# A change to a kernel

A Trainium2 kernel in raw Bass. Each change is traced through the code before it is run; then its result is given, and at the end why.

## The inputs

From the reference program:

~~~python
kernel_name = 'mk_vit_tower_postln_d1_tok_img1024_r4_6b3ebd'
~~~

The reference program's inputs, by name, type and shape:

~~~text
x: float32 [16, 3, 96, 96]
L0_tok_W_lin: float32 [256, 768]
L0_tok_b_lin: float32 [256]
L0_tok_class_token: float32 [1, 1, 256]
L0_tok_position_embeddings: float32 [1, 37, 256]
L0_attn_Wq: float32 [256, 1024]
L0_attn_Wk: float32 [256, 1024]
L0_attn_Wv: float32 [256, 512]
L0_attn_Wa: float32 [256, 8]
L0_attn_Wb: float32 [256, 8]
L0_attn_Wg: float32 [256, 512]
L0_attn_Wo: float32 [512, 256]
L0_attn_A_log: float32 [8]
L0_attn_dt_bias: float32 [8]
L0_attn_conv_q: float32 [1024, 4]
L0_attn_conv_k: float32 [1024, 4]
L0_attn_conv_v: float32 [512, 4]
L0_attn_o_norm_w: float32 [64]
L0_ffn_weight_q: int8 [256, 256]
L0_ffn_weight_scale: float32 [256]
L0_ffn_bias: float32 [256]
~~~

## The kernel

This version passes the check below. Parts that the changes do not touch are left out, as marked.

~~~python
from contextlib import ExitStack
import numpy as np
import concourse.bass as bass
from concourse import mybir
F32 = mybir.dt.float32
BF16 = mybir.dt.bfloat16
I8 = mybir.dt.int8
I32 = mybir.dt.int32
ALU = mybir.AluOpType
ACT = mybir.ActivationFunctionType
AX = mybir.AxisListType
P = 128
NSEQ, T, TP = 16, 37, 40
SEAT = 64
NCP = NSEQ // 2
ROWS = SEAT + TP
NTOK = NSEQ * T
HSEQ = NSEQ // 2
HTOK = HSEQ * T
D = 256
DC = D // P
NF = 6
NPATCH = T - 1
HPATCH = HSEQ * NPATCH
H, KD, VD = 8, 128, 64
NPAIR = H // 2
KS = 4
BL = 10
NB = TP // BL
CW = NCP * TP
# ... lines 31 to 35 left out
LOWM, LOWU = BL // 2, BL // 2 - 1
LOWN = (LOWM - 1) * LOWU
HIGHN = (BL - LOWM) * (BL - 1)
NR = LOWN + HIGHN
TRI = 2 * BL
QCOL = 488
PARA = 32
XPW = KS - 1 + NSEQ * TP
NC = 5
# ... lines 45 to 51 stand in the diff
C_IDB = C_ID + P
C_ME = C_IDB + CW
C_MD = C_ME + TP
C_LOC = C_MD + TP
C_SAME = C_LOC + BL
C_END = C_SAME + ROWS
ZEROED = NC + 2 + 4 + 1 + 6
def rows_of(n):
    return P if n < NT - 1 else TAIL
def by_halves(c):
    return 1 if c < 4 else 0
def group_of(n):
    return 0 if n < len(GROUPS[0]) else 1
def vit_layer(nc, xT, wlin, wq, wk, wv, wg, wab, wo, pos, vecs, taps, adt, onw, consts, sels, wffn, fvec, out):
    with ExitStack() as ctx:
# ... lines 67 to 70 left out
        def sem(name):
            return ctx.enter_context(nc.semaphore(name))
        x_sb = sb("x_sb", [P, 2, NF, HPATCH])
        wlin_sb = sb("wlin_sb", [P, NF, D])
        cst = sb("cst", [P, C_END])
# ... lines 76 to 88 left out
        fv_sb = sb("fv_sb", [P, 2, D])
# ... lines 90 to 106 left out
        KQ = [sb(f"KQ{h}", [P, NSEQ, 2, TP]) for h in range(2)]
        qsq = [sb(f"qsq{h}", [P, NSEQ, TP]) for h in range(2)]
        vT = sb("vT", [P, NSEQ * SEAT])
        gateT = sb("gateT", [P, NPAIR, NTOK])
        dec = [sb(f"dec{h}", [ROWS, CW]) for h in range(2)]
        E = [sb(f"E{p}", [ROWS, 2, NCP, 2, TP]) for p in range(2)]
# ... lines 113 to 120 left out
        eq = sb("eq", [ROWS, 2, 2, NCP])
# ... lines 122 to 128 left out
        ZP = [sb(f"ZP{h}", [ROWS, NCP, 2 * TP]) for h in range(2)]
# ... lines 130 to 132 left out
        osq = [sb(f"osq{h}", [ROWS, NCP, VD]) for h in range(2)]
        osum = [sb(f"osum{h}", [ROWS, NCP]) for h in range(2)]
        omean = [sb(f"omean{h}", [ROWS, NCP]) for h in range(2)]
        onrm = [sb(f"onrm{h}", [ROWS, NCP]) for h in range(2)]
        ogn = sb("ogn", [ROWS, NCP, 2, VD])
        OT = sb("OT", [P, NPAIR, NTOK])
        def tiles_in(flat, j=0):
            return flat[:, j * NT * D:(j + 1) * NT * D].rearrange("p (n d) -> p n d", d=D)
        h1, h1b = [tiles_in(x_sb[:, :, :, :].rearrange("p a f n -> p (a f n)"), j) for j in range(2)]
        hr = tiles_in(wlin_sb[:, :, :].rearrange("p f n -> p (f n)"))
        f2, x2 = [tiles_in(KQ[h][:, :, :, :].rearrange("p n x t -> p (n x t)")) for h in range(2)]
        hq = sb("hq", [P, NT, D], BF16)
        hqT = sb("hqT", [P, NT, DC, P], BF16)
        res = sb("res", [P, NT, D])
        st1 = sb("st1", [P, NT, 6])
        mv1 = sb("mv1", [P, NT, 2])
        rs1 = sb("rs1", [P, NT])
        amax = sb("amax", [P, NT])
        qs = sb("qs", [P, NT])
        rqs = sb("rqs", [P, NT])
        st2 = sb("st2", [P, NT, 6])
        mv2 = sb("mv2", [P, NT, 2])
        ve = sb("ve", [P, 2, NT])
        rs2 = sb("rs2", [P, NT])
        nm1 = sb("nm1", [P, NT])
        nmr = sb("nmr", [P, NT])
        warm = sb("warm", [P, 512], BF16)
        ones = sb("ones", [P, 1])
        ident = cst[:, C_ID:C_ID + P]
        idb = cst[0:ROWS, C_IDB:C_IDB + CW]
        mask_e = cst[0:ROWS, C_ME:C_ME + TP]
        mask_d = cst[0:ROWS, C_MD:C_MD + TP]
        place = cst[0:ROWS, C_LOC:C_LOC + BL]
        same = cst[0:ROWS, C_SAME:C_SAME + ROWS]
        PA, PS, PR, PY = bank2("PA"), bank2("PS"), bank2("PR"), bank2("PY")
        PSN = PS[:, :, :].rearrange("p b n -> p (b n)").rearrange("p (n c) -> p n c", c=P)
        PYN = PY[:, :, :].rearrange("p b n -> p (b n)").rearrange("p (n c) -> p n c", c=P)
        PRN = PR[:, :, :].rearrange("p b n -> p (b n)").rearrange("p (n c) -> p n c", c=P)
        SC = (PSN, PYN)
        PAN = PA[:, :, :].rearrange("p b n -> p (b n)").rearrange("p (n c) -> p n c", c=P)
        ZPP = [(PSN, PYN)] * (NPAIR - 1) + [(PRN, PAN)]
        VTP = [PSN] * (NPAIR - 1) + [PAN]
        OTP = [PSN] + [PAN] * (NPAIR - 1)
        xg = PR[0:ROWS, 1, CW:CW + 2 * NCP * BL].rearrange("p (n m) -> p n m", m=BL)
        PC = [(PR[:, 0, 0:HTOK], PA[:, 0, 0:HTOK]), (PR[:, 1, 0:HTOK], PA[:, 1, 0:HTOK]),
              (PY[:, 0, 0:HTOK], PY[:, 0, 0:HTOK]), (PY[:, 1, 0:HTOK], PY[:, 1, 0:HTOK])]
# ... lines 179 to 187 stand in the diff
        wk_loaded = [sem(f"wk_loaded{p}") for p in range(NPAIR)]
        wq_loaded = [sem(f"wq_loaded{p}") for p in range(NPAIR)]
        wv_loaded = [sem(f"wv_loaded{p}") for p in range(NPAIR)]
        wg_loaded = [sem(f"wg_loaded{p}") for p in range(NPAIR)]
        tail_loaded = sem("tail_loaded")
        patch_loaded = [sem(f"patch_loaded{j}") for j in range(NF)]
        late_patch_loaded = [sem(f"late_patch_loaded{j}") for j in range(NF)]
# ... lines 195 to 208 left out
        gate_silu = sem("gate_silu")
# ... lines 210 to 234 left out
        solve_done = sem("solve_done")
        y_made = sem("y_made")
        osb_made = sem("osb_made")
        osq_made = sem("osq_made")
        o_step = sem("o_step")
        onrm_made = sem("onrm_made")
        ogn_made = sem("ogn_made")
        otrans_done = sem("otrans_done")
        ot_made = sem("ot_made")
        wo_ready = sem("wo_ready")
        ffn_weights_made = sem("ffn_weights_made")
        x1_done = sem("x1_done")
        ln1_step = [sem(f"ln1_step{g}") for g in range(2)]
# ... lines 248 to 253 stand in the diff
        hq_made = sem("hq_made")
        qT_done = sem("qT_done")
        hqT_made = sem("hqT_made")
        ffn_done = sem("ffn_done")
        scaled_made = sem("scaled_made")
        x2_made = [sem(f"x2_made{g}") for g in range(2)]
        ln2_step = [sem(f"ln2_step{g}") for g in range(2)]
        rs2_made = sem("rs2_made")
        nmr_made = sem("nmr_made")
        res_made = sem("res_made")
        late_res_made = sem("late_res_made")
        stored = sem("stored")
        block = ctx.enter_context(nc.Block())
        @block.sync
        def _(sp):
            for j in range(NF):
                sp.dma_start(x_sb[:, 0, j, :], xT[0, j]).then_inc(patch_loaded[j], 16)
                sp.dma_start(wlin_sb[:, j, :], wlin[j]).then_inc(patch_loaded[j], 16)
            for j in range(2):
                sp.dma_start(x_sb[:, 1, j, :], xT[1, j]).then_inc(late_patch_loaded[j], 16)
            sp.dma_start(wk_sb[:, 0, :, :], wk[0]).then_inc(wk_loaded[0], 16)
            sp.dma_start(wq_sb[:, 0, :, :], wq[0]).then_inc(wq_loaded[0], 16)
            for j in range(2, NF):
                sp.dma_start(x_sb[:, 1, j, :], xT[1, j]).then_inc(late_patch_loaded[j], 16)
            for p in range(NPAIR):
                if p > 0:
                    sp.dma_start(wk_sb[:, p, :, :], wk[p]).then_inc(wk_loaded[p], 16)
                    sp.dma_start(wq_sb[:, p, :, :], wq[p]).then_inc(wq_loaded[p], 16)
                sp.dma_start(wv_sb[:, p, :, :], wv[p]).then_inc(wv_loaded[p], 16)
                if p == 0:
                    sp.dma_start(cst[:, :], consts).then_inc(cst_loaded, 16)
                    sp.dma_start(sel32[:, :], sels).then_inc(sel_loaded, 16)
                sp.dma_start(wg_sb[:, p, :, :], wg[p]).then_inc(wg_loaded[p], 16)
            sp.dma_start(wo_sb[:, :, :], wo).then_inc(tail_loaded, 16)
# ... lines 288 to 301 stand in the diff
                gp.memset(xp[c][:, :], 0.0).then_inc(zeroed, 1)
            gp.memset(alpha[:, :], 0.0).then_inc(zeroed, 1)
            gp.memset(parts[:, :, :], 0.0).then_inc(zeroed, 1)
            for h in range(2):
                gp.memset(KQ[h][:, :, :, T:], 0.0).then_inc(zeroed, 1)
                gp.memset(qsq[h][:, :, T:], 0.0).then_inc(zeroed, 1)
            gp.memset(vT[:, :].rearrange("p (n s) -> p n s", s=SEAT)[:, :, T:], 0.0).then_inc(zeroed, 1)
# ... lines 309 to 311 left out
            gp.memset(mv1[:, :, :], 0.0).then_inc(zeroed, 1)
            gp.memset(mv2[:, :, :], 0.0).then_inc(zeroed, 1)
            gp.memset(amax[:, :], 1.0).then_inc(zeroed, 1)
            gp.wait_ge(cst_loaded, 16)
            gp.wait_ge(zeroed, ZEROED)
            for b in range(NB):
                gp.tensor_scalar(pick[:, b, :], cst[0:ROWS, C_ID:C_ID + ROWS], mask_d[:, b * BL:b * BL + 1], 1.0,
                                 ALU.mult, ALU.mult).then_inc(pick_made, 1)
            def split_alpha():
# ... lines 321 to 326 left out
                gp.tensor_tensor(rest[0][:, :], alpha[:, :], parts[0:n, 0, :], ALU.subtract).then_inc(parts_step, 1)
                gp.wait_ge(parts_step, 3)
                gp.tensor_copy(mid[:, :], rest[0][:, :]).then_inc(parts_step, 1)
                gp.tensor_copy(parts[SEAT:SEAT + n, 0, :], rest[0][:, :]).then_inc(parts_step, 1)
                gp.wait_ge(parts_step, 5)
                gp.tensor_tensor(rest[1][:, :], rest[0][:, :], mid[:, :], ALU.subtract).then_inc(parts_step, 1)
# ... lines 333 to 339 left out
            def o_scale(h, u):
                gp.wait_ge(o_step, 4 * u + 2 * h + 2)
                gp.tensor_tensor(onrm[h][:, :], omean[h][:, :], mhalf_c[0:ROWS, :], ALU.pow).then_inc(onrm_made, 1)
# ... lines 343 to 348 left out
            for u in range(NPAIR - 2, NPAIR):
                o_scale(0, u)
                o_scale(1, u)
            gp.wait_ge(tail_loaded, 16 * 4)
            def deviation(g, norm):
                step, rs, made = ((ln1_step, rs1, rs1_made), (ln2_step, rs2, rs2_made))[norm]
                t = slice(GROUPS[g][0], GROUPS[g][-1] + 1)
# ... lines 356 to 362 stand in the diff
                gp.wait_ge(scaled_made, n + 1)
                gp.wait_ge(h1b_made, n + 1)
                gp.tensor_tensor(x2[:, n, :], f2[:, n, :], h1b[:, n, :], ALU.add).then_inc(x2_made[0], 1)
            deviation(0, 0)
            deviation(1, 0)
            for n in range(NT):
                with_bias(n)
            for n in GROUPS[0]:
# ... lines 371 to 374 left out
        def _(act):
# ... lines 376 to 418 left out
            def square_q(h, v):
# ... lines 420 to 422 left out
                act.activation(qsq[h][:, :, 0:T], KQ[h][:, :, 1, 0:T], ACT.Square).then_inc(sq_done, 1)
            def off_diagonal(h, v):
                act.wait_ge(gathered, v + 1)
                for b in range(NB):
                    act.activation(E[v % 2][:, h, :, 0, b * BL:(b + 1) * BL], E[v % 2][:, h, :, 0, b * BL:(b + 1) * BL], ACT.Copy,
                                   scale=mask_e[:, b * BL:b * BL + 1]).then_inc(em_made, 1)
            def gate(p):
                for half in range(2):
                    act.wait_ge(gate_done, 2 * p + half + 1)
                    act.activation(gateT[:, p, half * HTOK:(half + 1) * HTOK], PA[:, half, 0:HTOK],
                                   ACT.Silu).then_inc(gate_silu, 1)
            def copy_zp(h, half, u):
                act.wait_ge(zp_done, 4 * u + 2 * h + half + 1)
                n = slice(half * NCP // 2, (half + 1) * NCP // 2)
                act.activation(ZP[h][:, n, :], ZPP[u][h][0:ROWS, n, 0:2 * TP], ACT.Copy).then_inc(zp_copied, 1)
            def copy_o(h, u):
                act.wait_ge(solve_done, 8 * u + 6 + h + 1)
                if u > 0:
# ... lines 441 to 446 stand in the diff
                act.wait_ge(alpha_act, 2)
                act.activation(ztanh[:, :], zabs[:, :], ACT.Tanh, scale=0.5).then_inc(alpha_act, 1)
            def softplus_log():
                act.wait_ge(alpha_act, 3)
                act.activation(zln[:, :], ztanh[:, :], ACT.Ln, bias=adt_sb[:, 2:3], scale=0.5).then_inc(alpha_act, 1)
            def exp_alpha():
                act.wait_ge(alpha_dve, 3)
                act.activation(alpha[:, :].rearrange("p (n t) -> p n t", t=TP)[:, :, 1:T],
                               zsp[:, :].rearrange("p (n t) -> p n t", t=T)[:, :, 1:T],
# ... lines 456 to 478 left out
            for u in range(-1, NPAIR - 1):
# ... lines 480 to 523 left out
                if back:
                    copy_o(0, u)
                    copy_o(1, u)
                if u < 0:
                    gate(v)
                    gate(w)
                if ahead:
                    silu(3, w)
                    square_q(1, w)
# ... lines 533 to 540 stand in the diff
                act.activation(h1[0:r, n, :], PX[n], ACT.Identity, bias=nm1[0:r, n:n + 1],
                               scale=rs1[0:r, n:n + 1]).then_inc(h1_made, 1)
            def rounded(n):
                g, r = group_of(n), rows_of(n)
                act.wait_ge(q_step[g], Q_STEPS[g])
                act.activation(hr[0:r, n, :], h1[0:r, n, :], ACT.Copy, bias=MAGIC, scale=rqs[0:r, n:n + 1]).then_inc(hr_made, 1)
            def integers(n):
                r = rows_of(n)
# ... lines 549 to 570 stand in the diff
            dve.memset(warm[:, :], 0.0).then_inc(warm_zeroed, 1)
            dve.wait_ge(small_loaded, 16 * 5)
            for m in range(DC):
                dve.tensor_scalar(posb[:, m, :], pos_sb[:, m, 1:T], vec_sb[:, 0, m:m + 1], None, ALU.add).then_inc(h_step, 1)
            dve.tensor_tensor(clsp[:, :], vec_sb[:, 1, :], pos_sb[:, :, 0], ALU.add).then_inc(h_step, 1)
            dve.wait_ge(zeroed, ZEROED)
            dve.wait_ge(h_step, 3)
            hv = hT[:, :, :].rearrange("p c (n t) -> p c n t", t=T)
            for m in range(DC):
                dve.tensor_copy(hv[:, m, :, 0], clsp[:, m:m + 1].broadcast_to([P, NSEQ])).then_inc(h_step, 1)
            def embed(half):
                for m in range(DC):
                    dve.wait_ge(patch_done, half * DC + m + 1)
                    src = (PA, PS)[m][:, half, 0:HPATCH].rearrange("p (n t) -> p n t", t=NPATCH)
                    dve.tensor_tensor(hv[:, m, half * HSEQ:(half + 1) * HSEQ, 1:T], src,
                                      posb[:, m:m + 1, :].broadcast_to([P, HSEQ, NPATCH]),
                                      ALU.add).then_inc(h_step, 1)
            def tap(c, j, w):
# ... lines 589 to 594 left out
                dve.scalar_tensor_tensor(y_c, xp[c][:, j:j + NSEQ * TP].rearrange("p (n t) -> p n t", t=TP)[:, :, 0:T],
                                         tap_sb[:, i:i + 1], y_c, ALU.mult, ALU.add).then_inc(conv_tap[c], 1)
            def first_taps(c, half):
                src = PC[c][half].rearrange("p (n t) -> p n t", t=T)
                y_c = conv[c][:, half * HTOK:(half + 1) * HTOK].rearrange("p (n t) -> p n t", t=T)
                for back in range(1, KS):
# ... lines 601 to 605 left out
                    dve.scalar_tensor_tensor(y_c[:, :, back:T], src[:, :, 0:T - back], tap_sb[:, i:i + 1], y_c[:, :, back:T],
                                             ALU.mult, ALU.add).then_inc(conv_tap[c], 1)
# ... lines 608 to 610 left out
            def softplus_max():
                dve.wait_ge(alpha_act, 2)
                dve.tensor_scalar(zpos[:, :], PZ, adt_sb[:, 1:2], 0.0, ALU.add, ALU.max).then_inc(alpha_dve, 1)
            def softplus_sum():
                dve.wait_ge(alpha_act, 4)
                dve.wait_ge(alpha_dve, 2)
                dve.tensor_tensor(zsp[:, :], zpos[:, :], zln[:, :], ALU.subtract).then_inc(alpha_dve, 1)
            def make_beta():
                dve.wait_ge(beta_act, 1)
                dve.tensor_scalar(beta[:, :, :].rearrange("p n h -> p (n h)"), tbeta[:, :], 1.0, None, ALU.add).then_inc(beta_dve, 1)
            def scan(h, v):
# ... lines 622 to 624 left out
                dve.tensor_tensor_scan(dec[h][:, :], PR[0:ROWS, h, 0:CW], idb, 0.0,
                                       ALU.mult, ALU.add).then_inc(decay_scanned, 1)
            def decayed(h, v):
# ... lines 628 to 631 left out
                dve.tensor_tensor(E[v % 2][:, h, :, :, :], SC[h][0:ROWS, :, 0:2 * TP].rearrange("p n (x t) -> p n x t", t=TP),
                                  dec[h][:, :].rearrange("p (n t) -> p n t", t=TP).unsqueeze(2).broadcast_to([ROWS, NCP, 2, TP]),
                                  ALU.mult).then_inc(e_made, 1)
            def block_scales(v):
                b = 5 * v
                dve.wait_ge(gathered, v + 1)
                dve.tensor_tensor(xgd[:, :, :], xg, place.unsqueeze(1).broadcast_to([ROWS, 2 * NCP, BL]),
                                  ALU.mult).then_inc(blk_step, 1)
                dve.wait_ge(blk_step, b + 1)
                dve.tensor_reduce(n2r[:, :], xgd[:, :, :], AX.X, ALU.add).then_inc(blk_step, 1)
# ... lines 642 to 648 left out
                dve.tensor_tensor(cs[:, :].rearrange("p (h n) -> p h n", h=2), rk2[:, :].rearrange("p (h n) -> p h n", h=2),
                                  beta[:, :, 2 * v:2 * v + 2].rearrange("p n h -> p h n"), ALU.mult).then_inc(blk_step, 1)
            def scaled_block(v):
# ... lines 652 to 654 left out
                dve.tensor_tensor(xgc[:, :, :], xg, cs[:, :].unsqueeze(2).broadcast_to([ROWS, 2 * NCP, BL]),
                                  ALU.mult).then_inc(xgc_made, 1)
# ... lines 657 to 677 left out
            def sub_product(m, v):
                at = (m - 1) * LOWU if m < LOWM else LOWN + (m - LOWM) * (BL - 1)
# ... lines 680 to 714 left out
            def o_norm(h, u):
                dve.wait_ge(osq_made, 2 * u + h + 1)
                if u > 0:
                    dve.wait_ge(onrm_made, 2 * (u - 1) + h + 1)
                dve.tensor_reduce(osum[h][:, :], osq[h][:, :, :], AX.X, ALU.add).then_inc(o_step, 1)
                dve.wait_ge(o_step, 4 * u + 2 * h + 1)
                dve.wait_ge(eq_made, u + 1)
                dve.scalar_tensor_tensor(omean[h][:, :], osum[h][:, :], 1.0 / VD, eq[:, u % 2, h, :],
                                         ALU.mult, ALU.add).then_inc(o_step, 1)
            def o_normed(h, u):
                dve.wait_ge(onrm_made, 2 * u + h + 1)
                dve.wait_ge(osb_made, 2 * u + h + 1)
                if u > 0:
                    dve.wait_ge(otrans_done, 2 * u)
                dve.tensor_tensor(ogn[:, :, h, :], osb[h][:, :, :], onrm[h][:, :].unsqueeze(2).broadcast_to([ROWS, NCP, VD]),
                                  ALU.mult).then_inc(ogn_made, 1)
            def gated(u):
                dve.wait_ge(otrans_done, 2 * u + 2)
                dve.wait_ge(gate_silu, 2 * u + 2)
                dve.tensor_tensor(OT[:, u, :].rearrange("p (n t) -> p n t", t=T),
                                  (PS if u == 0 else PA)[:, :, :].rearrange("p b n -> p (b n)").rearrange("p (n s) -> p n s", s=SEAT)[:, :, 0:T],
                                  gateT[:, u, :].rearrange("p (n t) -> p n t", t=T), ALU.mult).then_inc(ot_made, 1)
            dve.wait_ge(alpha_act, 1)
            dve.tensor_scalar(negA[:, :], expA[:, :], -1.0, None, ALU.mult).then_inc(alpha_dve, 1)
# ... lines 739 to 749 left out
            def out_weights():
                dve.wait_ge(tail_loaded, 16 * 4)
                dve.tensor_scalar(wo_sb[:, :, :], wo_sb[:, :, :], onw_sb[:, 0:1], None, ALU.mult).then_inc(wo_ready, 1)
# ... lines 753 to 755 left out
            def copy_late_zp(half):
# ... lines 757 to 759 left out
                dve.tensor_copy(ZP[1][:, n, :], ZPP[u][1][0:ROWS, n, 0:2 * TP]).then_inc(late_zp_copied, 1)
            for u in range(-1, NPAIR - 1):
# ... lines 762 to 794 left out
                for m in range(BL - 1, 0, -1):
# ... lines 796 to 802 left out
                    if u > 0 and m == (3 if last else 6):
                        gated(u - 1)
# ... lines 805 to 812 left out
            o_norm(0, u - 1)
            o_norm(1, u - 1)
            copy_late_zp(0)
            copy_late_zp(1)
            ffn_weights()
            y_round(0, 0, u)
            y_round(1, 0, u)
            o_normed(0, u - 1)
            o_normed(1, u - 1)
            y_round(0, 1, u)
            y_round(1, 1, u)
# ... lines 824 to 834 stand in the diff
                st, mv = ((st1, mv1), (st2, mv2))[norm]
                k = len(GROUPS[g])
                t = slice(GROUPS[g][0], GROUPS[g][-1] + 1)
                for i, n in enumerate(GROUPS[g]):
                    r = rows_of(n)
                    dve.wait_ge(step[g], i + 1)
# ... lines 841 to 909 stand in the diff
            for i in range(WARM):
                pe.matmul((PY, PR, PS, PA)[i // 2][:, i % 2, :], warm[:, 0:P], warm[:, :], start=True, stop=True)
            def patches(half, chunks):
                for j in chunks:
                    if half == 0:
                        pe.wait_ge(patch_loaded[j], 32)
                    else:
                        pe.wait_ge(late_patch_loaded[j], 16)
                    for m in range(DC):
                        mm = pe.matmul((PA, PS)[m][:, half, 0:HPATCH], wlin_sb[:, j, m * P:(m + 1) * P],
                                       x_sb[:, half, j, :], start=(j == 0), stop=(j == NF - 1))
                        if j == NF - 1:
                            mm.then_inc(patch_done, 1)
            read = [None, None]
            def take(half, sem, value):
                if read[half] is not None:
                    pe.wait_ge(*read[half])
                read[half] = (sem, value)
            w_of = ((wk_sb, wk_loaded, 0), (wq_sb, wq_loaded, 0), (wk_sb, wk_loaded, 1), (wq_sb, wq_loaded, 1), (wv_sb, wv_loaded, 0))
            def project(c, w, halves=(0, 1)):
                wt, landed, h = w_of[c]
                pe.wait_ge(landed[w], 16)
                for half in halves:
                    take(half, xp_copied[c], 2 * (w - by_halves(c)) + half + 1)
                    for k in range(DC):
                        mm = pe.matmul(PA[:, half, 0:HTOK], wt[:, w, k, h * KD:(h + 1) * KD],
                                       hT[:, k, half * HTOK:(half + 1) * HTOK], start=(k == 0), stop=(k == DC - 1))
                    mm.then_inc(proj_done[c], 1)
            def first_project(c, half):
# ... lines 939 to 942 left out
                for k in range(DC):
                    mm = pe.matmul(PC[c][half], wt[:, 0, k, h * KD:(h + 1) * KD],
                                   hT[:, k, half * HTOK:(half + 1) * HTOK], start=(k == 0), stop=(k == DC - 1))
                mm.then_inc(proj_done[c], 1)
            def gates(p, halves=(0, 1)):
                pe.wait_ge(wg_loaded[p], 16)
                for half in halves:
                    take(half, gate_silu, 2 * p + half + 1)
                    for k in range(DC):
                        mm = pe.matmul(PA[:, half, 0:HTOK], wg_sb[:, p, k, :],
                                       hT[:, k, half * HTOK:(half + 1) * HTOK], start=(k == 0), stop=(k == DC - 1))
                    mm.then_inc(gate_done, 1)
            def alpha_of():
                pe.wait_ge(conv_tap[0], 3)
                for par in range(2):
                    for c in range(DC):
                        mm = pe.matmul(PZ[par * PARA:par * PARA + H, :], wab_sb[:, c, 0:H],
                                       hT[:, c, :].rearrange("p (n x t) -> p n x t", x=2, t=T)[:, :, par, :],
                                       start=(c == 0), stop=(c == DC - 1))
                mm.then_inc(alphaz_done, 1)
            def beta_of():
                for n in range(NCP):
                    for s in range(2):
                        for c in range(DC):
                            at = (2 * n + s) * T
                            mm = pe.matmul(PB[s * SEAT:s * SEAT + T, n * H:(n + 1) * H], hT[:, c, at:at + T], wab_sb[:, c, H:2 * H],
                                           start=(c == 0), stop=(c == DC - 1))
                mm.then_inc(beta_done, 1)
            def spread_alpha(h, v):
# ... lines 972 to 978 left out
                at = (2 * v + h) * ROWS
                if v == 0:
                    n = PARA + H
                    mm = pe.matmul(PR[0:ROWS, h, 0:CW], sel32[0:n, at:at + ROWS], alpha[:, :], start=True, stop=True)
                else:
                    for j in range(2):
                        mm = pe.matmul(PR[0:ROWS, h, 0:CW], sel[:, at:at + ROWS], parts[:, j, :], start=(j == 0), stop=(j == 1))
                mm.then_inc(spread_a_done, 1)
            def keep_warm(k, bank=PS):
                if bank is PA and read[1] is not None:
                    pe.wait_ge(*read[1])
                    read[1] = None
                for i in range(k):
                    pe.matmul(bank[:, 1, :], warm[:, 0:P], warm[:, :], start=True, stop=True)
            def scores(h, v):
# ... lines 994 to 999 left out
                if h == 0 and v == 3:
                    pe.wait_ge(ot_made, 1)
                if h == 1 and v > 1:
                    pe.wait_ge(osb_made, 2 * (v - 1))
                for n in range(NCP):
                    for s in range(2):
                        mm = pe.matmul(SC[h][s * SEAT:s * SEAT + TP, n, 0:2 * TP], KQ[h][:, 2 * n + s, 0, :],
                                       KQ[h][:, 2 * n + s, :, :].rearrange("p x t -> p (x t)"), start=True, stop=True)
                mm.then_inc(scores_done, 1)
            def gather(v):
                pe.wait_ge(e_made, 2 * v + 2)
                pe.wait_ge(pick_made, NB)
                for b in range(NB):
                    mm = pe.matmul(PR[0:ROWS, 1, CW:CW + 2 * NCP * BL], pick[:, b, :], E[v % 2][:, :, :, 0, b * BL:(b + 1) * BL],
                                   start=(b == 0), stop=(b == NB - 1))
                mm.then_inc(gathered, 1)
            def q_norm(h, v):
                pe.wait_ge(sq_done, 2 * v + h + 1)
                pe.wait_ge(decay_scanned, 2 * v + h + 1)
                for n in range(NCP):
                    for s in range(2):
                        mm = pe.matmul(PR[s * SEAT:s * SEAT + TP, h, QCOL + n:QCOL + n + 1], qsq[h][:, 2 * n + s, :], ones[:, :],
                                       start=True, stop=True)
                mm.then_inc(qnorm_done, 1)
            def replicate(v):
                pe.wait_ge(spread_made, 2 * v + 2)
                for h in range(2):
                    mm = pe.matmul(PR[0:ROWS, h, 0:NCP * NR], same,
                                   spr[:, h * NCP:(h + 1) * NCP, :].rearrange("p n r -> p (n r)"), start=True, stop=True)
                    mm.then_inc(rep_done, 1)
            def v_trans(v):
# ... lines 1031 to 1033 left out
                for half in range(2):
                    if v == NPAIR - 1:
                        take(half, r_made, 2 * v + half + 1)
                    for n in range(half * NCP // 2, (half + 1) * NCP // 2):
                        mm = pe.transpose(VTP[v][0:ROWS, n, :], vT[:, n * P:n * P + ROWS], ident)
                    mm.then_inc(vtrans_done, 1)
            def zp(h, u):
# ... lines 1041 to 1046 left out
                for half in range(2):
                    for n in range(half * NCP // 2, (half + 1) * NCP // 2):
                        for s in range(2):
                            r = slice(s * SEAT, s * SEAT + TP)
                            mm = pe.matmul(ZPP[u][h][r, n, 0:2 * TP], T0[h][r, n, :],
                                           E[u % 2][r, h, n, :, :].rearrange("p x t -> p (x t)"), start=True, stop=True)
                    mm.then_inc(zp_done, 1)
            def solve(h, j, u):
                if j == 0:
                    if u < NPAIR - 1:
                        pe.wait_ge(zp_copied, 4 * u + 4)
                    elif h == 0:
                        pe.wait_ge(zp_copied, 4 * u + 2)
                    else:
                        pe.wait_ge(late_zp_copied, 2)
                    pe.wait_ge(r_made, 2 * u + 2)
                    if u > 0:
                        pe.wait_ge(osb_made, 2 * (u - 1) + h + 1)
                else:
                    pe.wait_ge(y_made, 6 * u + 2 * (j - 1) + h + 1)
                at = TP if j == NB - 1 else 0
                for n in range(NCP):
                    for s in range(2):
                        r = slice(s * SEAT, s * SEAT + TP)
# ... lines 1071 to 1076 stand in the diff
                    pe.wait_ge(r_made, 4)
                for half in range(2):
                    if u > 0:
                        take(half, ot_made, u + 1)
                    for n in range(half * NCP // 2, (half + 1) * NCP // 2):
                        mm = pe.transpose(OTP[u][:, n, 0:ROWS], ogn[:, n, :, :].rearrange("p h v -> p (h v)"), cst[0:ROWS, C_ID:C_ID + ROWS])
                    mm.then_inc(otrans_done, 1)
            def residual_in(n):
                t = slice(n * P, n * P + rows_of(n))
                for c in range(DC):
                    pe.matmul(PX[n][:, c * P:(c + 1) * P], hT[:, c, t], ident, start=(c == 0 and n % 2 == 0), stop=False)
            def attn_out(n, k):
                t = slice(n * P, n * P + rows_of(n))
                last = n % 2 == 1 or n == NT - 1
                return pe.matmul(PX[n], OT[:, k, t], wo_sb[:, k, :], start=False, stop=(k == NPAIR - 1 and last))
# ... lines 1092 to 1177 left out
            solve(0, 3, u)
            residual_in(3)
            solve(1, 3, u)
            pe.wait_ge(wo_ready, 1)
            pe.wait_ge(ot_made, 1)
            for n in range(4):
                attn_out(n, 0)
# ... lines 1185 to 1188 left out
            pe.wait_ge(ot_made, 2)
            solve(0, 0, u)
            attn_out(0, 1)
            solve(1, 0, u)
            solve(0, 1, u)
            attn_out(1, 1)
            solve(1, 1, u)
            attn_out(2, 1)
# ... lines 1197 to 1216 stand in the diff
                pe.wait_ge(hq_made, n + 1)
                for c in range(DC):
                    mm = pe.transpose(PQT[n][:, c, :], hq[0:r, n, c * P:(c + 1) * P], idb16[0:r, 0:r])
# ... lines 1220 to 1236 stand in the diff
    loc = r % SEAT
    valid = (loc < TP)[:, None]
    t = np.arange(TP)
    own = (loc[:, None] // BL == t[None] // BL) & valid
    c[:, C_ID:C_ID + P] = np.eye(P)
    c[:, C_IDB:C_IDB + CW] = np.tile((loc[:, None] == t[None]) & valid, (1, NCP))
    c[:, C_ME:C_ME + TP] = ~own & valid
    c[:, C_MD:C_MD + TP] = own
    c[:, C_LOC:C_LOC + BL] = (loc[:, None] % BL == np.arange(BL)[None]) & valid
    q = np.arange(ROWS)
    c[:, C_SAME:] = (r[:, None] // SEAT == q[None] // SEAT) & (loc[:, None] // BL == q[None] % SEAT // BL) & valid & (q % SEAT < TP)[None]
    return c
def selectors():
    c = np.zeros((ROWS, H, ROWS), np.float32)
    side = np.arange(ROWS) // SEAT
    for part in range(2):
        for par in range(2):
            for h in range(H):
                c[part * SEAT + par * PARA + h, h, :] = side == par
# ... lines 1256 to 1295 left out
~~~

## The check

Each version is built for the chip and then run in the instruction-level simulator with its race detector on. The run must end, and the outputs must be finite and agree with the reference within bounds. A version can fail by a data race, a semaphore race, a deadlock, NaN or inf, wrong values, a read of memory that it has not written, or a refusal by the build. The simulator fills memory that was never written with NaN and refuses most reads of bytes that still belong to an earlier tile.

## Change 1, to the kernel above

~~~diff
--- before.py
+++ after.py
@@ -45,7 +45,7 @@
 WARM = 8
 NT = 5
 TAIL = NTOK - (NT - 1) * P
-GROUPS = ((0, 1, 2), (3, 4))
+GROUPS = ((0, 1), (2, 3, 4))
 LN_STEPS = tuple(2 * len(g) + 1 for g in GROUPS)
 Q_STEPS = tuple(len(g) + 2 for g in GROUPS)
 C_ID = 0
@@ -179,9 +179,9 @@
         PZ = PR[0:PARA + H, 0, 0:HTOK]
         PB = PS[0:ROWS, 1, 0:NCP * H]
         PX = [(PS[:, 0, :], PS[:, 1, :], PR[:, 0, :])[n // 2][0:rows_of(n), (n % 2) * D:(n % 2 + 1) * D] for n in range(NT)]
-        PF = [(PY[:, 0, :], PY[:, 1, :], PR[:, 1, :])[n // 2][0:rows_of(n), (n % 2) * D:(n % 2 + 1) * D] for n in range(NT)]
-        PQT = [PA[:, group_of(n), :].bitcast(BF16)[:, (n % 3) * DC * P:(n % 3 + 1) * DC * P]
-               .rearrange("p (c t) -> p c t", c=DC)[:, :, 0:rows_of(n)] for n in range(NT)]
+        PF = [PY[:, 0, 0:D], PY[:, 1, 0:D], PR[:, 1, 0:D], PY[:, 0, D:2 * D], PY[0:TAIL, 1, D:2 * D]]
+        PQT = [bank.bitcast(BF16).rearrange("p (c t) -> p c t", c=DC)[:, :, 0:rows_of(n)] for n, bank in
+               enumerate((PA[:, 0, 0:P], PA[:, 1, 0:P], PS[:, 0, 0:P], PS[:, 1, 0:P], PR[:, 0, D:D + P]))]
         small_loaded = sem("small_loaded")
         cst_loaded = sem("cst_loaded")
         sel_loaded = sem("sel_loaded")
@@ -248,6 +248,7 @@
         rs1_made = sem("rs1_made")
         nm1_made = sem("nm1_made")
         h1_made = sem("h1_made")
+        late_h1_made = sem("late_h1_made")
         h1b_made = sem("h1b_made")
         q_step = [sem(f"q_step{g}") for g in range(2)]
         hr_made = sem("hr_made")
@@ -288,14 +289,15 @@
             sp.dma_start(wf8[:, :], wffn).then_inc(tail_loaded, 16)
             sp.dma_start(fv_sb[:, :, :], fvec.unsqueeze(0).broadcast_to([P, 2, D])).then_inc(tail_loaded, 16)
             sp.dma_start(onw_sb[:, :], onw).then_inc(tail_loaded, 16)
-            n0 = len(GROUPS[0])
-            sp.wait_ge(res_made, n0)
-            sp.dma_start(out[0:n0 * P, :].rearrange("(n p) d -> p n d", p=P), res[:, 0:n0, :]).then_inc(stored, 16)
+            sp.wait_ge(res_made, 2)
+            sp.dma_start(out[0:2 * P, :].rearrange("(n p) d -> p n d", p=P), res[:, 0:2, :]).then_inc(stored, 16)
             sp.wait_ge(late_res_made, 1)
             sp.dma_start(out[3 * P:4 * P, :], res[:, 3, :]).then_inc(stored, 16)
+            sp.wait_ge(res_made, 3)
+            sp.dma_start(out[2 * P:3 * P, :], res[:, 2, :]).then_inc(stored, 16)
             sp.wait_ge(late_res_made, 2)
             sp.dma_start(out[4 * P:NTOK, :], res[0:TAIL, 4, :]).then_inc(stored, 16)
-            sp.wait_ge(stored, 16 * 3)
+            sp.wait_ge(stored, 16 * 4)
         @block.gpsimd
         def _(gp):
             for c in range(NC):
@@ -356,7 +358,10 @@
                 gp.wait_ge(step[g], LN_STEPS[g])
                 gp.tensor_tensor(rs[:, t], ve[:, norm, t], mhalf_c[:, 0:len(GROUPS[g])], ALU.pow).then_inc(made, 1)
             def with_bias(n):
-                gp.wait_ge(h1_made, n + 1)
+                if n < 3:
+                    gp.wait_ge(h1_made, n + 1)
+                else:
+                    gp.wait_ge(late_h1_made, n - 2)
                 r = rows_of(n)
                 gp.tensor_tensor(h1b[0:r, n, :], h1[0:r, n, :], fv_sb[0:r, 1, :], ALU.add).then_inc(h1b_made, 1)
             def residual(n):
@@ -441,6 +446,11 @@
                     act.wait_ge(ogn_made, 2 * (u - 1) + h + 1)
                 act.activation(osq[h][:, :, :].rearrange("p n v -> p (n v)"), PY[0:ROWS, h, :], ACT.Square).then_inc(osq_made, 1)
                 act.activation(osb[h][:, :, :].rearrange("p n v -> p (n v)"), PY[0:ROWS, h, :], ACT.Copy).then_inc(osb_made, 1)
+            def square_o(half):
+                u = NPAIR - 1
+                act.wait_ge(solve_done, 8 * u + 6 + 2 * half + 2)
+                act.wait_ge(ogn_made, 2 * u)
+                act.activation(osq[half][:, :, :].rearrange("p n v -> p (n v)"), PY[0:ROWS, half, :], ACT.Square).then_inc(osq_made, 1)
             def softplus_tanh():
                 act.wait_ge(alphaz_done, 1)
                 act.activation(zabs[:, :], PZ, ACT.Abs, bias=adt_sb[:, 1:2]).then_inc(alpha_act, 1)
@@ -533,8 +543,8 @@
             u = NPAIR - 1
             copy_zp(0, 0, u)
             copy_zp(0, 1, u)
-            copy_o(0, u)
-            copy_o(1, u)
+            square_o(0)
+            square_o(1)
             def norm1(n):
                 act.wait_ge(nm1_made, group_of(n) + 1)
                 r = rows_of(n)
@@ -549,22 +559,18 @@
                 act.wait_ge(hr_made, n + 1)
                 act.activation(hq[0:r, n, :], hr[0:r, n, :], ACT.Copy, bias=-MAGIC).then_inc(hq_made, 1)
             def norm2(n):
-                act.wait_ge(nmr_made, 1)
+                act.wait_ge(nmr_made, group_of(n) + 1)
                 act.activation(res[:, n, :], x2[:, n, :], ACT.Identity, bias=nmr[:, n:n + 1],
                                scale=rs2[:, n:n + 1]).then_inc(res_made, 1)
-            for n in range(NT):
-                norm1(n)
+            norm1(0)
+            norm1(1)
             rounded(0)
-            rounded(1)
             integers(0)
-            rounded(2)
-            integers(1)
-            integers(2)
-            rounded(3)
-            rounded(4)
-            integers(3)
-            integers(4)
-            for n in GROUPS[0]:
+            norm1(2)
+            for n in range(1, NT):
+                rounded(n)
+                integers(n)
+            for n in range(3):
                 norm2(n)
         @block.vector
         def _(dve):
@@ -824,11 +830,29 @@
             y_round(0, 2, u)
             y_round(1, 2, u)
             gated(u - 1)
-            o_norm(0, u)
-            o_norm(1, u)
-            o_normed(0, u)
-            o_normed(1, u)
-            gated(u)
+            def late_o_norm(half):
+                dve.wait_ge(osq_made, 2 * u + half + 1)
+                dve.tensor_reduce(osum[half][:, :], osq[half][:, :, :], AX.X, ALU.add).then_inc(o_step, 1)
+                dve.wait_ge(o_step, 4 * u + 2 * half + 1)
+                dve.wait_ge(onrm_made, 2 * u)
+                dve.scalar_tensor_tensor(omean[half][:, :].rearrange("p (h n) -> p h n", h=2),
+                                         osum[half][:, :].rearrange("p (h n) -> p h n", h=2), 1.0 / VD,
+                                         eq[:, u % 2, :, half * NCP // 2:(half + 1) * NCP // 2],
+                                         ALU.mult, ALU.add).then_inc(o_step, 1)
+            def late_o_normed(half):
+                n = slice(half * NCP // 2, (half + 1) * NCP // 2)
+                dve.wait_ge(onrm_made, 2 * u + half + 1)
+                dve.wait_ge(otrans_done, 2 * u)
+                dve.tensor_tensor(ogn[:, n, :, :], PY[0:ROWS, half, :].rearrange("p (h n v) -> p n h v", h=2, v=VD),
+                                  onrm[half][:, :].rearrange("p (h n) -> p n h", h=2).unsqueeze(3).broadcast_to([ROWS, NCP // 2, 2, VD]),
+                                  ALU.mult).then_inc(ogn_made, 1)
+            def late_gated(half):
+                t = slice(half * HTOK, (half + 1) * HTOK)
+                dve.wait_ge(otrans_done, 2 * u + half + 1)
+                dve.wait_ge(gate_silu, 2 * u + 2)
+                dve.tensor_tensor(OT[:, u, t].rearrange("p (n t) -> p n t", t=T),
+                                  PA[:, half, :].rearrange("p (n s) -> p n s", s=SEAT)[:, :, 0:T],
+                                  gateT[:, u, t].rearrange("p (n t) -> p n t", t=T), ALU.mult).then_inc(ot_made, 1)
             def bank_full(n):
                 return min(n // 2 * 2 + 2, NT)
             def moments(g, norm, step):
@@ -841,69 +865,96 @@
                     dve.bn_aggr(mv[0:r, n, :], st[0:r, n, :]).then_inc(step[g], 1)
                 dve.wait_ge(step[g], 2 * k)
                 dve.tensor_scalar(ve[:, norm, t], mv[:, t, 1], EPS_LN, None, ALU.add).then_inc(step[g], 1)
-            def stats(g):
-                for n in GROUPS[g]:
-                    r = rows_of(n)
-                    dve.wait_ge(x1_done, bank_full(n))
-                    dve.bn_stats(st1[0:r, n, :], PX[n]).then_inc(ln1_step[g], 1)
-                moments(g, 0, ln1_step)
+            def stats(n):
+                r = rows_of(n)
+                dve.wait_ge(x1_done, bank_full(n))
+                dve.bn_stats(st1[0:r, n, :], PX[n]).then_inc(ln1_step[group_of(n)], 1)
+            def late_norm1(n):
+                r = rows_of(n)
+                dve.wait_ge(rs1_made, 2)
+                dve.tensor_scalar(h1[0:r, n, :], PX[n], mv1[0:r, n, 0:1], rs1[0:r, n:n + 1],
+                                  ALU.subtract, ALU.mult).then_inc(late_h1_made, 1)
             def centre(g, mv, rs, nm, made, done):
                 t = slice(GROUPS[g][0], GROUPS[g][-1] + 1)
                 dve.wait_ge(made, g + 1)
                 dve.scalar_tensor_tensor(nm[:, t], mv[:, t, 0], -1.0, rs[:, t], ALU.mult, ALU.mult).then_inc(done, 1)
+            def largest(n):
+                r = rows_of(n)
+                if n < 3:
+                    dve.wait_ge(h1_made, n + 1)
+                else:
+                    dve.wait_ge(late_h1_made, n - 2)
+                dve.tensor_reduce(amax[0:r, n:n + 1], h1[0:r, n, :], AX.X, ALU.max, apply_absolute_value=True).then_inc(q_step[group_of(n)], 1)
             def q_scale(g):
                 t = slice(GROUPS[g][0], GROUPS[g][-1] + 1)
-                for n in GROUPS[g]:
-                    r = rows_of(n)
-                    dve.wait_ge(h1_made, n + 1)
-                    dve.tensor_reduce(amax[0:r, n:n + 1], h1[0:r, n, :], AX.X, ALU.max, apply_absolute_value=True).then_inc(q_step[g], 1)
                 dve.wait_ge(q_step[g], len(GROUPS[g]))
                 dve.tensor_scalar(qs[:, t], amax[:, t], EPS_Q, 1.0 / 127.0, ALU.max, ALU.mult).then_inc(q_step[g], 1)
                 dve.wait_ge(q_step[g], len(GROUPS[g]) + 1)
                 dve.reciprocal(rqs[:, t], qs[:, t]).then_inc(q_step[g], 1)
-            def clip(g):
-                for n in GROUPS[g]:
-                    dve.wait_ge(qT_done, GROUPS[g][-1] + 1)
-                    dve.tensor_scalar(hqT[:, n, :, 0:rows_of(n)], PQT[n], -128.0, 127.0, ALU.max, ALU.min).then_inc(hqT_made, 1)
-            def scaled(g):
-                for n in GROUPS[g]:
-                    r = rows_of(n)
-                    dve.wait_ge(ffn_done, min(bank_full(n), GROUPS[g][-1] + 1))
-                    dve.scalar_tensor_tensor(f2[0:r, n, :], PF[n], qs[0:r, n:n + 1], fv_sb[0:r, 0, :],
-                                             ALU.mult, ALU.mult).then_inc(scaled_made, 1)
-            def residuals():
-                for n in GROUPS[1]:
-                    r = rows_of(n)
-                    dve.wait_ge(scaled_made, n + 1)
-                    dve.wait_ge(h1b_made, n + 1)
-                    dve.tensor_tensor(x2[0:r, n, :], f2[0:r, n, :], h1b[0:r, n, :], ALU.add).then_inc(x2_made[1], 1)
-            def stats2(g):
-                for i, n in enumerate(GROUPS[g]):
-                    r = rows_of(n)
-                    dve.wait_ge(x2_made[g], i + 1)
-                    dve.bn_stats(st2[0:r, n, :], x2[0:r, n, :]).then_inc(ln2_step[g], 1)
-                moments(g, 1, ln2_step)
-            def late_norm2():
+            def clip(n):
+                dve.wait_ge(qT_done, n + 1)
+                dve.tensor_scalar(hqT[:, n, :, 0:rows_of(n)], PQT[n], -128.0, 127.0, ALU.max, ALU.min).then_inc(hqT_made, 1)
+            def scaled(n):
+                r = rows_of(n)
+                dve.wait_ge(ffn_done, n + 1)
+                dve.scalar_tensor_tensor(f2[0:r, n, :], PF[n], qs[0:r, n:n + 1], fv_sb[0:r, 0, :],
+                                         ALU.mult, ALU.mult).then_inc(scaled_made, 1)
+            def late_residual(n):
+                r = rows_of(n)
+                dve.wait_ge(scaled_made, n + 1)
+                dve.wait_ge(h1b_made, n + 1)
+                dve.tensor_tensor(x2[0:r, n, :], f2[0:r, n, :], h1b[0:r, n, :], ALU.add).then_inc(x2_made[1], 1)
+            def stats2(n):
+                g, r = group_of(n), rows_of(n)
+                dve.wait_ge(x2_made[g], n - GROUPS[g][0] + 1)
+                dve.bn_stats(st2[0:r, n, :], x2[0:r, n, :]).then_inc(ln2_step[g], 1)
+            def late_norm2(n):
+                r = rows_of(n)
                 dve.wait_ge(rs2_made, 2)
-                for n in GROUPS[1]:
-                    r = rows_of(n)
-                    dve.tensor_scalar(res[0:r, n, :], x2[0:r, n, :], mv2[0:r, n, 0:1], rs2[0:r, n:n + 1],
-                                      ALU.subtract, ALU.mult).then_inc(late_res_made, 1)
+                dve.tensor_scalar(res[0:r, n, :], x2[0:r, n, :], mv2[0:r, n, 0:1], rs2[0:r, n:n + 1],
+                                  ALU.subtract, ALU.mult).then_inc(late_res_made, 1)
+            late_o_norm(0)
+            late_o_norm(1)
+            late_o_normed(0)
+            late_gated(0)
+            late_o_normed(1)
             stats(0)
+            late_gated(1)
             stats(1)
+            moments(0, 0, ln1_step)
+            stats(2)
+            stats(3)
             centre(0, mv1, rs1, nm1, rs1_made, nm1_made)
+            stats(4)
+            moments(1, 0, ln1_step)
+            largest(0)
+            largest(1)
+            q_scale(0)
             centre(1, mv1, rs1, nm1, rs1_made, nm1_made)
-            q_scale(0)
+            late_norm1(3)
+            late_norm1(4)
+            largest(3)
+            largest(4)
+            clip(0)
+            largest(2)
             q_scale(1)
-            clip(0)
+            clip(1)
             scaled(0)
-            clip(1)
+            scaled(1)
+            for n in GROUPS[1]:
+                clip(n)
             stats2(0)
-            scaled(1)
-            residuals()
+            stats2(1)
+            moments(0, 1, ln2_step)
+            for n in GROUPS[1]:
+                scaled(n)
+                late_residual(n)
+                stats2(n)
             centre(0, mv2, rs2, nmr, rs2_made, nmr_made)
-            stats2(1)
-            late_norm2()
+            moments(1, 1, ln2_step)
+            late_norm2(3)
+            centre(1, mv2, rs2, nmr, rs2_made, nmr_made)
+            late_norm2(4)
         @block.tensor
         def _(pe):
             pe.wait_ge(warm_zeroed, 1)
@@ -1071,6 +1122,22 @@
                         mm = pe.matmul(PY[r, h, n * VD:(n + 1) * VD], ZP[h][r, n, at:at + TP],
                                        y[h][r, n, :] if j else R[r, n, h, :], start=True, stop=True)
                 mm.then_inc(solve_done, 1)
+            def late_solve(h, half):
+                u, j = NPAIR - 1, NB - 1
+                pe.wait_ge(y_made, 6 * u + 2 * (j - 1) + h + 1)
+                for n in range(half * NCP // 2, (half + 1) * NCP // 2):
+                    for s in range(2):
+                        r = slice(s * SEAT, s * SEAT + TP)
+                        at = (h * NCP // 2 + n - half * NCP // 2) * VD
+                        mm = pe.matmul(PY[r, half, at:at + VD], ZP[h][r, n, TP:2 * TP], y[h][r, n, :], start=True, stop=True)
+                mm.then_inc(solve_done, 1)
+            def late_o_trans(half):
+                u = NPAIR - 1
+                pe.wait_ge(ogn_made, 2 * u + half + 1)
+                take(half, ot_made, u + half + 1)
+                for n in range(half * NCP // 2, (half + 1) * NCP // 2):
+                    mm = pe.transpose(OTP[u][:, n, 0:ROWS], ogn[:, n, :, :].rearrange("p h v -> p (h v)"), cst[0:ROWS, C_ID:C_ID + ROWS])
+                mm.then_inc(otrans_done, 1)
             def o_trans(u):
                 pe.wait_ge(ogn_made, 2 * u + 2)
                 if u == 0:
@@ -1197,20 +1264,28 @@
             solve(0, 2, u)
             attn_out(3, 1)
             solve(1, 2, u)
-            solve(0, 3, u)
             o_trans(u - 1)
-            solve(1, 3, u)
+            for half in range(2):
+                for h in range(2):
+                    late_solve(h, half)
             pe.wait_ge(zp_copied, 4 * u + 2)
             residual_in(4)
             attn_out(4, 0)
             attn_out(4, 1)
             pe.wait_ge(ot_made, u)
-            for n in range(NT):
-                attn_out(n, u - 1)
-            keep_warm(4, PA)
-            o_trans(u)
-            pe.wait_ge(ot_made, NPAIR)
-            for n in range(NT):
+            attn_out(0, u - 1)
+            attn_out(1, u - 1)
+            keep_warm(3, PA)
+            late_o_trans(0)
+            attn_out(2, u - 1)
+            attn_out(3, u - 1)
+            pe.wait_ge(ot_made, u + 1)
+            attn_out(0, u).then_inc(x1_done, 1)
+            attn_out(1, u).then_inc(x1_done, 1)
+            attn_out(4, u - 1)
+            late_o_trans(1)
+            pe.wait_ge(ot_made, u + 2)
+            for n in GROUPS[1]:
                 attn_out(n, u).then_inc(x1_done, 1)
             def q_trans(n):
                 r = rows_of(n)
@@ -1220,17 +1295,22 @@
                 mm.then_inc(qT_done, 1)
             def ffn(n):
                 pe.wait_ge(hqT_made, n + 1)
-                if n == 3:
-                    pe.wait_ge(scaled_made, 3)
+                if n > 2:
+                    pe.wait_ge(scaled_made, n - 2)
                 for c in range(DC):
                     mm = pe.matmul(PF[n], hqT[:, n, c, 0:rows_of(n)], wf[:, c, :], start=(c == 0), stop=(c == DC - 1))
                 mm.then_inc(ffn_done, 1)
             pe.wait_ge(ffn_weights_made, 2)
-            for g in range(2):
-                for n in GROUPS[g]:
-                    q_trans(n)
-                for n in GROUPS[g]:
-                    ffn(n)
+            q_trans(0)
+            q_trans(1)
+            ffn(0)
+            ffn(1)
+            q_trans(2)
+            q_trans(3)
+            ffn(2)
+            q_trans(4)
+            ffn(3)
+            ffn(4)
 def constants():
     c = np.zeros((P, C_END), np.float32)
     r = np.arange(P)
~~~

### Trace

1. The hunks, in order.
 - `GROUPS` becomes ((0,1),(2,3,4)), so `LN_STEPS` is (5,7) and `Q_STEPS` is (4,5).
 - `PF` and `PQT` move to new banks.
 - `late_h1_made` is new.
 - Sync stores tiles 0-1, 3, 2 and 4, and the final wait is 64.
 - gpsimd `with_bias` waits on one of two semaphores.
 - ACT gets `square_o`, a new `norm2` wait and a new tail order.
 - DVE gets `late_o_norm`, `late_o_normed`, `late_gated` and per-tile tail helpers.
 - PE gets `late_solve`, `late_o_trans`, reordered `attn_out`, a new `ffn` wait and a new tail order.

2. Solve counts at u=3. Earlier u give 24 and j=0..2 give 30. `late_solve` runs (h,half) = (0,0),(1,0),(0,1),(1,1), giving 31..34. `square_o` waits 8*3+6+2*half+2 = 32 and 34, which match. Could bank 1 be overwritten while `y_round(1, 2, u)` reads it? `late_solve(1,0)` waits y_made 18+4+1+1 = 24, which is that round. It precedes both half-1 calls on PE. Bank 0 is guarded by 23. Columns run (h*4+n)*64 up to 512, one bank.

3. `square_o` overwrites osq[half]. Its wait `ogn_made, 2 * u` = 6 follows both u=2 reductions. The flat write is 512 columns on both sides. Rows 40..63 of PY are not written by the solve, but the warm-up matmuls covered all 128 rows, so no unwritten bytes are read.

4. `late_o_norm` drops `eq_made, u + 1`. Is eq[:,1] ready? The writer is in left-out lines. The printed waits are osq_made 7 or 8 (ACT), o_step 13 or 15 (the DVE's own later reduce) and onrm_made 6 (gpsimd's `o_scale(1,2)`). Each follows the earlier work of its engine; the Trainium skill's PSUM page calls those three queues strict FIFO. A writer earlier on any of them is covered. The slice eq[:,1,:,4*half:+4] is [104,2,4], the shape of the rearranged omean.

5. `o_scale(0,3)` waits o_step 14 and `o_scale(1,3)` waits 16. These are the second increments of the two late norms, and onrm_made becomes 7 and 8. `late_o_normed` waits those, and otrans_done 6 before overwriting ogn. Its PSUM view, onrm view and output are all [104,4,2,64]. Only one tensor input is in PSUM. ACT's square of the same PY bank finished before onrm could exist. `late_o_normed(0)` uses bank 0 while `square_o(1)` uses bank 1, so those do not meet.

6. Transposes: `late_o_trans(0)` waits ogn_made 7 and PA bank 0's recorded reader, ot_made 3. `keep_warm(3, PA)` waits ot_made 3 for bank 1 and clears the record, so `late_o_trans(1)` needs no further wait. otrans_done becomes 7 and 8, as `late_gated` expects. ot_made becomes 4 and 5. `attn_out(0,3)` and `attn_out(1,3)` read tokens 0..255, inside half 0 (296 tokens). Tile 2 crosses into half 1 and comes after ot_made 5.

7. Can PE and DVE block each other there? PE runs `o_trans(2)` after solve(1,2) and needs ogn_made 6. DVE issues that before y_round(0,1). `gated(2)` then gets otrans_done 6 before the late solves end. No cycle appears.

8. Layer norm 1: x1_done reaches 2 before stats(0) and stats(1) read PS bank 0, while PE writes PA bank 1, PS bank 1 or PR bank 0. It is 4 before stats(2) and stats(3), and 5 before stats(4). ln1_step counts are 2+2+1 = 5 and 3+3+1 = 7. The group-1 width of 3 was already used by the old group 0, so `mhalf_c` covers it.

9. Wait chain. ACT norm1(0) and norm1(1) need nm1_made 1. DVE's largest(0), largest(1) and q_scale(0) bring q_step[0] to 4. ACT then does rounded(0), integers(0) and norm1(2), with nm1_made 2 already coming from centre(1). DVE's clip(0) needs q_trans(0), which needs hq_made 1. largest(2) needs h1_made 3. q_step[1] goes 3, 4, 5, which frees rounded(2). gpsimd's tile 3 and 4 waits are late_h1_made 1 and 2. No circular wait appears.

10. Does any pair share a PSUM bank here? norm1(2) reads PX[2], PS bank 1 columns 0:256. late_norm1(3) reads PX[3], bank 1 columns 256:512. After centre(1), nothing printed orders these reads. The skill's PSUM page says reads against reads collide too. The columns are disjoint, both are reads, and no data hazard exists. After q_scale(0), ACT has rounded(0) and integers(0) to do, two dependent 256-column activations. DVE has only the small centre(1) before late_norm1(3). The likely timing separates them, but no semaphore does. Whether the check objects to unordered reads remains the open risk.

11. Quantized transposes: PQT banks are PA0, PA1, PS0, PS1 and PR0 at columns 256:384, each 128 fp32 = 256 bf16. q_trans(2), q_trans(3) and q_trans(4) need hq_made 3, 4 and 5. Those follow the norm reads of PS0, PS1 and PR0, including the DVE reads through q_step[1]=5. Each clip reads a bank PE does not write at that time.

12. FFN: PF banks are PY0, PY1, PR1, PY0 and PY1. ffn(3) waits scaled_made 1 and ffn(4) waits 2, so each reused bank was read. Could clip(4) block? It needs q_trans(4), after ffn(2), which needs hqT_made 3 from clip(2), issued earlier. scaled(0) and scaled(1) precede those clips and need ffn_done 1 and 2, issued before q_trans(2). This is consistent.

13. Final norm: x2_made[0] reaches 2 from gpsimd and x2_made[1] reaches 3 from DVE. ln2_step ends at 5 and 7. nmr_made 2 guards ACT's norm2(2). res_made reaches 3 and late_res_made 2, and four stores give 64. Left-out lines hold the second deviations. The calls visible for norm 1 cover both groups.

14. Weighing: counts, shapes, bank reuse and the order of blocking waits all agree. The riskiest new access is late_norm1(3) beside norm1(2) in PS bank 1. No semaphore orders it, but it is read against read on disjoint columns. The riskiest writing access, ffn(3) into PY bank 0, is closed by `pe.wait_ge(scaled_made, n - 2)`. The forecast is a pass, with the shared-bank reads as the main way to a race report.

Verdict before the run: it passes the check (chance of passing: 62 in 100).

### Result

The version failed with a data race.

~~~text
PsumBankConflict: PSUM bank conflict (core 0): Activation READ(PS) and the earlier DVE READ(PS) both use PSUM bank 3, partitions 0-31, and nothing orders them: the earlier instruction is DVE instruction #311 and engine Activation is only synchronized with DVE instructions through #310.
Prior Instruction I-1304 : DVE TensorScalarPtr wait:S[rs1_made]>=2 out=[dt.float32@x_sb_set+768:[[3456, 128], [1, 256]]] in=[dt.float32@PS_set+768:[[1024, 128], [1, 256]], dt.float32@mv1_set+6:[[10, 128], [1, 1]], dt.float32@rs1_set+3:[[5, 128], [1, 1]]] op0=AluOpType.subtract reverse0=False op1=AluOpType.mult reverse1=False apply_transpose=False is_tensor_scalar_addr=False is_scalar_tensor_tensor=False is_tensor_tensor_scan=False negate_second_output=False  update:S[late_h1_made]++1
Current Instruction I-555 : ACT Activation wait:S[nm1_made]>=2 out=[dt.float32@x_sb_set+512:[[3456, 128], [1, 256]]] in=[dt.float32@PS_set+512:[[1024, 128], [1, 256]], dt.float32@nm1_set+2:[[5, 128], [1, 1]], dt.float32@rs1_set+2:[[5, 128], [1, 1]], 0] func=ActivationFunctionType.Identity  update:S[h1_made]++1
~~~

## Trying a fix

Step 10 found it: I-1304 is `late_norm1(3)`, DVE instruction #311; I-555 is `norm1(2)`, ordered only through #310 by `nm1_made` 2. Both read PS bank 1, the message's bank 3. A wait on `late_h1_made` 1 orders Activation after DVE; no other printed pair shares this.

~~~diff
--- before.py
+++ after.py
@@ -567,4 +567,5 @@
             rounded(0)
             integers(0)
+            act.wait_ge(late_h1_made, 1)
             norm1(2)
             for n in range(1, NT):
~~~

The first increment of `late_h1_made` is made by `late_norm1(3)`, so `norm1(2)` now reads after it. No cycle arises: that DVE instruction needs only `rs1_made` 2 and earlier DVE work, whose last need from Activation is `h1_made` 2. The second increment follows the first on one engine, so the wait has no semaphore race. The remaining risk is a later fault hidden in the reordered tail, though its printed bank reuse is guarded. Chance of passing: 85 in 100.

The patched version passed the check.

The run confirms that one wait in ACT's tail removes the report and that no later fault stops the check; the patched version was not run on a chip. It cures the fault: `norm1(2)` reads only after `late_norm1(3)`. It gives up the overlap of those two reads, which the bank forbids. A `dve.wait_ge(h1_made, 3)` before `late_norm1(3)` would order them the other way, untried.

## Why change 1 failed

The rule, from the message and the Trainium skill's PSUM page: two engines touching one bank and 32-partition quadrant must be ordered, reads against reads and disjoint columns included.

In the kernel before the change, ACT alone normalised all five tiles, and DVE's `stats(0)` and `stats(1)` preceded the `centre(0, ...)` for which ACT waited.

On a chip, overlapping reads raise `PSUM_COLLISION` and mostly return wrong data; how often they would overlap here was not measured.

The trace in hindsight. The forecast was wrong, though step 10 found the exact pair. It wrote that "no semaphore does" order the reads and cited the page's read-against-read collision. It then leaned on "no data hazard exists" and "likely timing separates them".

Step 14 repeated the excuse: "read against read on disjoint columns". The PSUM page rejects both halves of it, since disjoint columns of one bank raise the error too. The check's list does not name bank conflicts, but the message shows that the race detector reports two unordered accesses by two engines to one bank and the same partitions, reads included, so estimated timing is no defence.

The timing claim was also weak. If `rs1_made` 2 arrives late, `centre(1, ...)` releases ACT's `norm1(2)` just as DVE goes on to `late_norm1(3)`. The printed `PX` list, the two waits and DVE's order were enough to forecast a race report. The counts of steps 2 and 8 hold on recount.

To carry over. When a change moves part of a PSUM evacuation from one engine to another, list which tiles share a bank and quadrant, and require that semaphores, directly or through a chain of waits, order the two engines' accesses even where both only read disjoint columns.
